# Normalised graph aggregation with a residual, then top-two mixture-of-experts feed-forward

A Trainium2 kernel in raw Bass, and a series of changes to it. Each change is traced through the code, then its result is given.

The kernel normalises node rows, gathers them along edges, sums them per destination window with matmuls, adds the sums into `acc`, applies a linear layer and a gate, and routes each node to two experts. The routed nodes are processed in two sets, in tiles of `T` = 256 rows. For each tile the pool engine gathers rows and their expert weights into `yg`, the tensor engine transposes them into `ps_y` and runs the expert matmuls, the scalar engine applies Gelu and carries the weights through `w_next` and `w_now`, and the vector engine splits operands into high and low parts and scales the result in `ost`. The pool then adds `ost` into `out` by accumulating indirect DMA. Each engine has its own instruction stream, and explicit semaphore counts order every buffer that is shared between them.

## The inputs

The reference program's inputs, by name, type and shape:

~~~text
x: float32 [3125, 256]
src: int32 [53125]
dst: int32 [53125]
edge_weight: float32 [53125]
L0_gnn_weight: float32 [256, 256]
L0_gnn_bias: float32 [256]
L0_ffn_Wg: float32 [256, 8]
L0_ffn_bg: float32 [8]
L0_ffn_W1: float32 [8, 256, 1024]
L0_ffn_b1: float32 [8, 1024]
L0_ffn_W2: float32 [8, 1024, 256]
L0_ffn_b2: float32 [8, 256]
~~~

## The kernel

This version passes the check below. Parts that the changes do not touch are left out, as marked.

~~~python
import concourse.bass as bass
from concourse import mybir
from contextlib import ExitStack
PAD_ROWS = 256
CHUNK_BLOCKS = ((4, 3, 3, 2), (5, 6, 2))
class Order:
    def __init__(self, eng, sem):
        self.eng, self.sem, self.n = eng, sem, 0
    def mark(self, ins):
        self.n += 1
        ins.then_inc(self.sem, 1)
        return self.n
    def need(self, n):
        self.eng.wait_ge(self.sem, n)
    def own(self, ins):
        self.need(self.mark(ins))
class EdgeSems:
    def __init__(self, sem, name, ring):
        self.idx = sem(f"s_{name}_idx")
        self.window = sem(f"s_{name}_window")
        self.used = sem(f"s_{name}_used")
        self.acc = sem(f"s_{name}_acc")
        self.gathered = [sem(f"s_{name}_gathered{k}") for k in range(ring)]
class Chunk:
    def __init__(self, index, first_block, blocks, rows):
        self.index, self.first, self.blocks, self.nodes = index, first_block * rows, blocks, blocks * rows
        self.a, self.z = first_block, first_block + blocks
class NodeSet:
    def __init__(self, index, chunks, tile, experts):
        self.index, self.chunks = index, chunks
        self.first_block, self.blocks = chunks[0].a, chunks[-1].z - chunks[0].a
        self.nodes = sum(c.nodes for c in chunks)
        self.max_tiles = (2 * self.nodes - experts) // tile + experts
# ... lines 34 to 44 left out
class SetSems:
    def __init__(self, sem, s, halves):
        def own(what):
            return sem(f"s{s.index}_{what}")
        self.route = own("route")
        self.tile_in = [own(f"tile_in{h}") for h in range(halves)]
        self.tile_t, self.tile_w, self.y_hi, self.y_split = map(own, ("tile_t", "tile_w", "y_hi", "y_split"))
        self.hidden, self.gelu, self.h_hi, self.h_split = map(own, ("hidden", "gelu", "h_hi", "h_split"))
        self.result, self.biased, self.staged, self.index = map(own, ("result", "biased", "staged", "index"))
        self.added = [own(f"added{h}") for h in range(halves)]
def gnn_moe_layer(nc, x, src, dst, edge_w, w_gnn, b_gnn, w_gate, b_gate, w1, b1, w2, b2, out):
    f32, f32r, i32 = mybir.dt.float32, mybir.dt.float32r, mybir.dt.int32
    ACT, ALU, AX = mybir.ActivationFunctionType, mybir.AluOpType, mybir.AxisListType
    N, D = x.shape
    E = src.shape[0]
    X = w_gate.shape[1]
    H = w1.shape[2]
    KD, KH = D // 128, H // 128
    EPS = 1e-5
    NEG = -3.0e38
    P, NB, CB = 125, 25, 5
    NC = NB // CB
    assert P * NB == N
    PA = 112
    T = 256
    TH = T // 128
    NQ = KH // 2
    SC = 1024
    STEPS = KD * H // SC
    assert PAD_ROWS == T and KD * H == KH * D
    GT, WIN = 4, 64
    GE = GT * 128
    NG = -(-E // GE)
    NP = NG // 2
    RING = 2 * GT
    assert NP * 2 == NG
    LAST = E - (NG - 1) * GE
    NWIN = -(-N // WIN)
    CHUNKS = []
# ... lines 84 to 86 left out
    SETS = [NodeSet(0, CHUNKS[:L0], T, X), NodeSet(1, CHUNKS[L0:], T, X)]
    BM = max(s.blocks for s in SETS)
    CM = max(c.blocks for c in CHUNKS)
    TPE = -(-max(s.nodes for s in SETS) // T)
    CAP = TH * TPE
    NH = X * CAP
    NHP = NH + 2 * TH
    NT = max(s.max_tiles for s in SETS) + 2
    DY = D + X
    assert CHUNKS[-1].z == NB
    RB = 3
    COMPLETE = [-(-((c.first + c.nodes) * E * 100 // N + 36 * 2 * GE) // (200 * GE)) for c in CHUNKS[:-1]] + [NP]
    DURING = 2
    U0 = COMPLETE[L0 - 1] + DURING
    UMAX = max(U0 + SETS[0].max_tiles, NP) + 2
    REST = 8
    assert NP - REST + 1 >= COMPLETE[L0] and NP - REST + 5 >= COMPLETE[-2]
    xn_d = nc.dram_tensor("xn_d", (N, D), f32, kind="Internal").ap()
    y_d = [nc.dram_tensor(f"y{s.index}_d", (s.nodes, DY), f32, kind="Internal").ap() for s in SETS]
    def by_partition(a, blocks):
        return a.rearrange("(p b) d -> p b d", b=blocks)
    def of_chunk(a, c, first=0):
        return by_partition(a[c.first - first:c.first - first + c.nodes, :], c.blocks)
    def flat(a):
        return a.rearrange("p a b -> p (a b)")
    SPANS = ((0, PA), (PA, P))
    with ExitStack() as ctx:
        def sb(name, shape, dt=f32, stack=ctx):
            return stack.enter_context(nc.sbuf_tensor(name, shape, dt))
        def pb(name, shape):
            return ctx.enter_context(nc.psum_tensor(name, shape, f32))
        def sem(name):
            return ctx.enter_context(nc.semaphore(name))
# ... lines 120 to 154 left out
        G = sb("G", [128, RING, D])
        S = sb("S", [128, RING, WIN])
        xr = sb("xr", [P, 2, CM, D])
        yr = sb("yr", [P, 2, CM, DY])
        yt_sb = sb("yt_sb", [128, 2, KD, P])
        bn = sb("bn", [P, NB, 6])
# ... lines 161 to 168 left out
        SHX = 4
# ... lines 170 to 185 left out
        def weight_parts(k):
            return [sb(f"{n}_{k}", shape, f32r) for n, shape in
                    (("w1_hi", [128, KD, H]), ("w1_lo", [128, KD, H]), ("w2_hi", [128, KH, D]), ("w2_lo", [128, KH, D]))]
# ... lines 189 to 201 left out
        h_lo = sb("h_lo", [128, KH, T], f32r)
        yg = sb("yg", [128, TH, DY])
        w_next, w_now = (sb(n, [128, TH, X]) for n in ("w_next", "w_now"))
        y_hi = sb("y_hi", [128, KD, T], f32r)
        y_lo = sb("y_lo", [128, KD, T], f32r)
# ... lines 207 to 231 left out
        def split_steps(x, which):
            w1_hi, w1_lo, w2_hi, w2_lo = parts[x % 2]
            raw, hi, lo = (w1_raw, w1_hi, w1_lo) if which == 1 else (w2_raw, w2_hi, w2_lo)
            raw, hi, lo = (flat(a[:, :, :]) for a in (raw, hi, lo))
            return [(raw[:, c:c + SC], hi[:, c:c + SC], lo[:, c:c + SC]) for c in range(0, KD * H, SC)]
        STEPS_OF = []
# ... lines 238 to 241 left out
        def steps_of(c):
            return [step for step in STEPS_OF if step[1] is c]
        def cut_of(eng, i):
            a = eng.value_load(cuts_i[0:1, 0, i:i + 1], min_val=0, max_val=UMAX - 2)
            z = eng.value_load(cuts_i[0:1, 0, i + 1:i + 2], min_val=0, max_val=UMAX - 2)
            return a, z, eng.value_load(cuts_i[0:1, 1, i:i + 1], min_val=0, max_val=UMAX - 2)
# ... lines 248 to 255 left out
            def edge_rows(to, a, done, fill):
                sp.dma_start(to[0:NG - 1, :], a[0:full].rearrange("(g j) -> g j", j=GE)).then_inc(done, 16)
                sp.dma_start(to[NG - 1:NG, 0:LAST], a[full:E].rearrange("(g j) -> g j", g=1)).then_inc(done, 16)
                if fill:
                    sp.dma_start(to[NG - 1:NG, LAST:GE],
                                 a[E - (GE - LAST):E].rearrange("(g j) -> g j", g=1)).then_inc(done, 16)
# ... lines 262 to 278 left out
            def load_weights(x):
                if x:
                    sp.wait_ge(s_split1, STEPS * x)
                sp.dma_start(w1_raw[:, :, :], w1[x % X].rearrange("(k p) h -> p k h", p=128)).then_inc(s_raw1, 16)
                if x:
                    sp.wait_ge(s_split2, STEPS * x)
                sp.dma_start(w2_raw[:, :, :], w2[x % X].rearrange("(k p) d -> p k d", p=128)).then_inc(s_raw2, 16)
            def load_x(c):
                for a, z in SPANS:
                    sp.dma_start(xr[a:z, c.index % 2, 0:c.blocks, :], of_chunk(x, c)[a:z, :, :]).then_inc(ch.x[c.index], 16)
# ... lines 289 to 314 left out
        def _(pool):
            own = Order(pool, s_pool).own
            def ramp(to, pattern, base=0, step=0):
                own(pool.iota(to, pattern, base=base, channel_multiplier=step, allow_small_or_imprecise_dtypes=True))
# ... lines 319 to 327 left out
            ramp(iota_mx[:, :], [[1, X]], base=-X)
            ramp(iota_h[:, :], [[1, NH]], base=-NH)
            ramp(tile_no[:, :], [[1, NT]])
            ramp(thr[:, :, :], [[0, X], [T, TPE]])
            ramp(thr_w[:, :], [[WIN, NWIN]])
            ramp(pad_i[:, :], [[128, TH]], base=N, step=1)
            for s in SETS:
                ramp(pad_row[s.index][:, :], [[0, NH // TH], [128, TH]], base=N + 1 - s.chunks[0].first, step=1)
                for c in s.chunks:
                    ramp(node1[s.index][:, c.a - s.first_block:c.z - s.first_block], [[1, c.blocks]],
                         base=c.first - s.chunks[0].first + 1, step=c.blocks)
                own(pool.memset(slot_read[s.index][:, :], 0))
                own(pool.memset(slot_add[s.index][:, :], 0))
            for t in (rel_t, src_t, ew_t):
                own(pool.memset(t[:, NG:2 * UMAX, :], 0))
            own(pool.memset(base_r[:, NG:2 * UMAX], 0.0))
            own(pool.memset(run[:, 0, :], 0.0))
            for c in CHUNKS[:-1]:
                own(pool.memset(chunk_end[:, c.index:c.index + 1], float(c.first + c.nodes)))
            for i in range(REST + 1):
                own(pool.memset(cut_lo[:, i:i + 1], float(NP - REST + i if i else 0)))
            for k in range(2):
                own(pool.memset(scx[k][:, 0:SHX], 0.0))
            own(pool.memset(zeros[:, :, :], 0.0))
            own(pool.memset(acc[:, :, :], 0.0))
            pool.sem_inc(s_const, 1)
            def gather_pair(q, u):
                for h in range(RING // 2):
                    pool.wait_ge(q.idx, u * (RING // 2) + h + 1)
                    pool.sem_inc(s_go, 1)
                    for k in (2 * h, 2 * h + 1):
                        pool.indirect_dma_start(G[:, k, :], None, xn_d,
                                                bass.IndirectOffsetOnAxis(idx_ring[:, k:k + 1], 0)).then_inc(q.gathered[k], 16)
            pool.wait_ge(s_tables, 1)
            n_pre = pool.value_load(before_i[0:1, 0:1], min_val=0, max_val=NWIN)
            pool.wait_ge(s_xn_rows, 32 * NC)
            with pool.If(n_pre):
                with pool.Fori(0, n_pre) as ps:
                    with pool.Fori(0, NP) as i:
                        gather_pair(pre, ps * NP + i)
                pool.wait_ge(pre.acc, n_pre * NG + 2)
            with pool.Fori(0, U0 + 1) as u:
                gather_pair(main, u)
            for s, q in zip(SETS, sems):
                k = s.index
                if k == 0:
                    own(pool.memset(ost[:, :, :], 0.0))
                pool.wait_ge(s_zero_rows, 16)
                for h in range(TH):
                    pool.indirect_dma_start(out, bass.IndirectOffsetOnAxis(pad_i[:, h:h + 1], 0),
                                            zeros[:, h, :], None, compute_op=ALU.add).then_inc(q.added[h], 16)
                pool.wait_ge(q.route, 1)
                for c in s.chunks:
                    pool.wait_ge(ch.stored[c.index], 64)
                def column(tile):
                    return pool.value_load(tile_col[k][0:1, bass.ds(tile, 1)], min_val=0, max_val=NH + TH)
                def gather(col, n):
                    pool.tensor_copy(gat_i[:, :], slot_read[k][:, bass.ds(col, TH)]).then_inc(q.index, 1)
                    pool.wait_ge(q.index, n)
                    pool.sem_inc(s_go, 1)
                    for h in range(TH):
                        pool.indirect_dma_start(yg[:, h, :], None, y_d[k],
                                                bass.IndirectOffsetOnAxis(gat_i[:, h:h + 1], 0)).then_inc(q.tile_in[h], 16)
                gather(column(0), 1)
                pool.wait_ge(q.tile_w, 1)
                gather(column(1), 2)
                for e in range(X):
                    first = pool.value_load(starts[k][0:1, e:e + 1], min_val=e, max_val=s.max_tiles - 1)
                    end = pool.value_load(starts[k][0:1, e + 1:e + 2], min_val=e + 1, max_val=s.max_tiles)
                    with pool.Fori(first, end) as g:
                        col, later = column(g), column(g + 2)
                        pool.wait_ge(q.tile_w, g * 2 + 3)
                        gather(later, g * 2 + 3)
                        if k == 0:
                            gather_pair(main, g + (U0 + 1))
                        for h in range(TH):
                            pool.wait_ge(q.added[h], (g + 1) * 16)
                        pool.tensor_copy(add_i[:, :], slot_add[k][:, bass.ds(col, TH)]).then_inc(q.index, 1)
                        pool.wait_ge(q.index, g * 2 + 4)
                        pool.wait_ge(q.staged, (g + 2) * TH)
                        pool.sem_inc(s_go, 1)
                        for h in range(TH):
                            pool.indirect_dma_start(out, bass.IndirectOffsetOnAxis(add_i[:, h:h + 1], 0),
                                                    ost[:, h, :], None, compute_op=ALU.add).then_inc(q.added[h], 16)
                for h in range(TH):
                    pool.wait_ge(q.added[h], (end + 1) * 16)
                    pool.wait_ge(q.tile_in[h], (end + 2) * 16)
                if k == 0:
                    pool.sem_inc(s_go, 1)
                    pool.wait_ge(s_cuts, 1)
                    n = pool.value_load(cuts_i[0:1, 1, REST:REST + 1], min_val=0, max_val=NP - 1)
                    with pool.If(n):
                        with pool.Fori(end + (U0 + 1), NP) as u:
                            gather_pair(main, u)
        @block.scalar
        def _(act):
            def root(var, done, waited, a, z):
                act.wait_ge(var, waited)
                nc.scalar.activation(sq[:, a:z], ve[:, a:z], ACT.Sqrt).then_inc(done, 1)
            for c in range(NC + 1):
                if c < NC:
                    root(s_var, s_root, c + 1, c * CB, (c + 1) * CB)
                if c >= 1:
                    act.wait_ge(s_scale, c)
                    for b in range((c - 1) * CB, c * CB):
                        nc.scalar.activation(xn_sb[:, b, :], x_sb[:, b, :], ACT.Identity, bias=nmr[:, b:b + 1],
                                             scale=rstd[:, b:b + 1]).then_inc(s_xn, 1)
            src_v = flat(src_t[:, :, :])
            def numbers(q, u, i, j):
                for h in (2 * j, 2 * j + 1):
                    act.wait_ge(q.used, u * RING + 2 * h + 2)
                    nc.scalar.activation(idx_ring[:, 2 * h:2 * h + 2],
                                         src_v[:, bass.ds(i * RING + 2 * h, 2)], ACT.Copy).then_inc(q.idx, 1)
            def split_high(x, which):
                raw_in, done = ((s_raw1, s_hi1), (s_raw2, s_hi2))[which - 1]
                act.wait_ge(raw_in, 16 * (x + 1))
                for raw, hi, lo in split_steps(x, which):
                    nc.scalar.activation(hi, raw, ACT.Copy).then_inc(done, 1)
            act.wait_ge(s_tables, 1)
            n_pre = act.value_load(before_i[0:1, 0:1], min_val=0, max_val=NWIN)
            with act.If(n_pre):
                with act.Fori(0, n_pre) as ps:
                    with act.Fori(0, NP) as i:
                        for j in range(2):
                            numbers(pre, ps * NP + i, i, j)
                act.wait_ge(pre.acc, n_pre * NG + 2)
                act.sem_inc(s_over, 1)
            for j in range(2):
                numbers(main, 0, 0, j)
            split_high(0, 1)
            split_high(0, 2)
            def group(u, j):
                numbers(main, u + 1, u + 1, j)
            def pair(u):
                group(u, 0)
                group(u, 1)
            def pairs(a, z):
                with act.Fori(a, z) as u:
                    pair(u)
            def normalise(c):
                act.wait_ge(ch.scale, c.index + 1)
                if c.index >= 2:
                    act.wait_ge(ch.stored[c.index - 2], 64)
                for b in range(c.a, c.z):
                    place = (slice(None), c.index % 2, b - c.a, slice(None))
                    nc.scalar.activation(yr[place][:, 0:D], xr[place], ACT.Identity, bias=nmr[:, b:b + 1],
                                         scale=rstd[:, b:b + 1]).then_inc(ch.y, 1)
            def copy_turned(c):
                for b in range(c.a, c.z):
                    act.wait_ge(ch.yt, b + 1)
                    if b >= 2:
                        act.wait_ge(ch.gate, b - 1)
                    nc.scalar.activation(yt_sb[:, b % 2, :, :],
                                         places[b % 2][:, 0:KD * 128].rearrange("q (k p) -> q k p", p=128)[:, :, 0:P],
                                         ACT.Copy).then_inc(ch.yt_sb, 1)
            def chunk_root(c):
                root(ch.var, ch.root, c.index + 1, c.a, c.z)
            def exponential(c):
                act.wait_ge(ch.delta, c.index + 1)
                nc.scalar.activation(ex[:, 0:c.blocks], dl[:, 0:c.blocks], ACT.Exp).then_inc(ch.exp, 1)
            def whole_chunk(c, beside):
                chunk_root(c)
                beside(0)
                normalise(c)
                beside(1)
                copy_turned(c)
                beside(2)
                exponential(c)
                beside(3)
            done = 0
            for c in SETS[0].chunks:
                u = COMPLETE[c.index]
                pairs(done, u)
                whole_chunk(c, lambda n: group(u + n // 2, n % 2))
                done = u + 2
            for s, q in zip(SETS, sems):
                k = s.index
                if k == 1:
                    def rest(i, j=None):
                        a, z, n = cut_of(act, i)
                        with act.If(n):
                            if j is None:
                                pairs(a, z)
                            else:
                                group(a, j)
                    act.wait_ge(s_cuts, 1)
                    rest(0)
                    whole_chunk(s.chunks[0], lambda n: rest(1 + n // 2, n % 2))
                    rest(3)
                    rest(4)
                    whole_chunk(s.chunks[1], lambda n: rest(5 + n // 2, n % 2))
                    rest(7)
                    whole_chunk(s.chunks[2], lambda n: None)
                act.wait_ge(q.route, 1)
                act.wait_ge(s_b1_t, 1)
                def keep_weights(n):
                    act.wait_ge(q.tile_t, n)
                    nc.scalar.activation(w_next[:, :, :], yg[:, :, D:DY], ACT.Copy).then_inc(q.tile_w, 1)
                keep_weights(1)
                for e in range(X):
                    nxt = k * X + e + 1
                    first = act.value_load(starts[k][0:1, e:e + 1], min_val=e, max_val=s.max_tiles - 1)
                    end = act.value_load(starts[k][0:1, e + 1:e + 2], min_val=e + 1, max_val=s.max_tiles)
                    if nxt < len(SETS) * X:
                        if e >= 1:
                            act.wait_ge(q.hidden, first * NQ)
                        split_high(nxt, 1)
                    with act.Fori(first, end) as g:
                        for j in range(NQ):
                            act.wait_ge(q.hidden, g * NQ + j + 1)
                            act.wait_ge(q.h_split, g * NQ + j + 1)
                            for m in range(2):
                                c = 2 * j + m
                                nc.scalar.activation(hf[:, j % 2, m, :], ps_h[:, j % 2, m * T:(m + 1) * T], ACT.Gelu,
                                                     bias=b1_t[:, e * KH + c:e * KH + c + 1]).then_inc(q.gelu, 1)
                        act.wait_ge(q.staged, (g + 1) * TH)
                        act.wait_ge(q.tile_w, g * 2 + 1)
                        nc.scalar.activation(w_now[:, :, :], w_next[:, :, :], ACT.Copy).then_inc(q.tile_w, 1)
                        act.wait_ge(q.tile_w, g * 2 + 2)
                        keep_weights(g + 2)
                        if k == 0:
                            pair(g + U0)
                    if nxt < len(SETS) * X:
                        if e >= 1:
                            act.wait_ge(q.result, first)
                        split_high(nxt, 2)
        @block.tensor
        def _(pe):
            pe.wait_ge(s_const, 1)
            banks = (ps_h[:, 0, :], ps_h[:, 1, :], ps_y[:, :])
            for k, rows in enumerate((e_f, xe_f, we_f)):
                if k < 2:
                    pe.wait_ge(s_rows, k + 1)
                else:
                    pe.wait_ge(s_weights, 32)
                for c in range(GT):
                    last = nc.tensor.transpose(banks[k][:, c * NG:(c + 1) * NG], rows[:, c * 128:(c + 1) * 128],
                                               ident[0:NG, 0:NG])
                last.then_inc(s_cols, 1)
            for k in range(2):
                nc.tensor.transpose(ps_m[0:1, k * 128:k * 128 + NG], base_f[:, 2 * k:2 * k + 1], ident[0:NG, 0:NG])
            pe.wait_ge(s_b1, 16)
            nc.tensor.transpose(ps_b1, b1_in[:, :], ident[0:X * KH, 0:X * KH]).then_inc(s_cols, 1)
            def sum_group(q, u, j):
                pe.wait_ge(q.acc, u * 2 + j + 1)
                for c in range(GT):
                    k = j * GT + c
                    pe.wait_ge(q.window, u * RING + k + 1)
                    pe.wait_ge(q.gathered[k], (u + 1) * 16)
                    for m in range(KD):
                        last = nc.tensor.matmul(ps_agg[:, j, m * WIN:(m + 1) * WIN],
                                                G[:, k, m * 128:(m + 1) * 128], S[:, k, :],
                                                start=(c == 0 and m == 0), stop=(c == GT - 1 and m == KD - 1))
                    last.then_inc(q.used, 1)
            pe.wait_ge(s_tables, 1)
            n_pre = pe.value_load(before_i[0:1, 0:1], min_val=0, max_val=NWIN)
            pe.sem_inc(pre.used, RING)
            pe.sem_inc(main.used, RING)
            with pe.If(n_pre):
                with pe.Fori(0, n_pre) as ps:
                    with pe.Fori(0, NP) as i:
                        for j in range(2):
                            sum_group(pre, ps * NP + i, j)
                pe.wait_ge(pre.acc, n_pre * NG + 2)
            def group(u, j):
                sum_group(main, u, j)
            def pair(u):
                group(u, 0)
                group(u, 1)
            def pairs(a, z):
                with pe.Fori(a, z) as u:
                    pair(u)
            def linear(c):
                pe.wait_ge(main.acc, COMPLETE[c.index] * 2 + 2)
                if c.index:
                    pe.wait_ge(ch.yt_sb, c.a)
                    pe.wait_ge(ch.logits, c.index)
                v = acc[:, :, c.first:c.first + c.nodes].rearrange("q k (p b) -> q k b p", b=c.blocks)
                for b in range(c.a, c.z):
                    if b >= c.a + 2:
                        pe.wait_ge(ch.sum, b - 1)
                    for m in range(KD):
                        last = nc.tensor.matmul(places[b % 2][0:P, 0:D], v[:, m, b - c.a, :], wn_sb[:, m, :],
                                                start=(m == 0), stop=(m == KD - 1))
                    last.then_inc(ch.lin, 1)
            def gate(c, b):
                pe.wait_ge(ch.yt_sb, b + 1)
                for m in range(KD):
                    last = nc.tensor.matmul(ps_gate[:, (b - c.a) * X:(b - c.a + 1) * X], yt_sb[:, b % 2, m, :],
                                            wg_sb[:, m, :], start=(m == 0), stop=(m == KD - 1))
                last.then_inc(ch.gate, 1)
# ... lines 619 to 630 left out
            def ranks(c):
                pe.wait_ge(ch.mask, c.index + 1)
                mk, n = flat(mask[:, 0:c.blocks, :]), c.blocks * X
                nc.tensor.matmul(ps_o[0:P, 1, 0:n], tri[0:P, 0:P], mk, start=True, stop=True)
                nc.tensor.matmul(ps_o[0:P, 1, n:2 * n], ones[0:P, 0:P], mk, start=True, stop=True).then_inc(ch.rank, 1)
            def slots(c):
                for n, _, lo, hi, first, last_ in steps_of(c):
                    pe.wait_ge(ch.onehot, n + 1)
                    for j in range(2):
                        for b in range(hi - lo):
                            last = nc.tensor.matmul(ps_inv, oh_lo[:, n % 2, j, b, :], oh_hi[:, n % 2, j, b, :],
                                                    start=(first and j == 0 and b == 0),
                                                    stop=(last_ and j == 1 and b == hi - lo - 1))
                    last.then_inc(ch.onehot_used, 1)
            def whole_chunk(c, beside):
                linear(c)
                beside(0)
                beside(1)
                turn(c)
                beside(2)
                ranks(c)
                beside(3)
                slots(c)
# ... lines 654 to 661 left out
            for s, q in zip(SETS, sems):
                k = s.index
                if k == 1:
                    def rest(i, j=None):
                        a, z, n = cut_of(pe, i)
                        with pe.If(n):
                            if j is None:
                                pairs(a, z)
                            else:
                                group(a, j)
                    pe.wait_ge(sems[0].biased, end + 1)
                    pe.wait_ge(sems[0].y_split, end + 1)
                    pe.sem_inc(s_over, 1)
                    pe.wait_ge(s_cuts, 1)
# ... lines 676 to 682 left out
                def transpose_tile(n):
                    for h in range(TH):
                        pe.wait_ge(q.tile_in[h], n * 16)
                    for h in range(TH):
                        for m in range(KD):
                            last = nc.tensor.transpose(ps_y[:, m * T + h * 128:m * T + (h + 1) * 128],
                                                       yg[:, h, m * 128:(m + 1) * 128], ident[:, :])
                    last.then_inc(q.tile_t, 1)
                pe.wait_ge(q.route, 1)
                transpose_tile(1)
# ... lines 693 to 695 left out
                for e in range(X):
# ... lines 697 to 701 left out
                    with pe.Fori(first, end) as g:
                        pe.wait_ge(q.y_split, g + 1)
                        for j in range(NQ):
                            pe.wait_ge(q.gelu, (g * NQ + j) * 2 + 2)
# ... lines 706 to 729 left out
        def _(dve):
            order = Order(dve, s_dve)
            own, mark, need = order.own, order.mark, order.need
            V = nc.vector
# ... lines 734 to 750 left out
            def scales(roots, done, waited, a, z):
                dve.wait_ge(roots, waited)
                own(V.reciprocal(nwt[:, a:z], sq[:, a:z]))
                own(V.tensor_tensor(nwt[:, a:z], nwt[:, a:z], ve[:, a:z], ALU.mult))
                own(V.tensor_tensor(nwt[:, a:z], nwt[:, a:z], sq[:, a:z], ALU.add))
                own(V.tensor_scalar(nwt[:, a:z], nwt[:, a:z], 0.5, None, ALU.mult))
                own(V.reciprocal(rstd[:, a:z], nwt[:, a:z]))
                V.scalar_tensor_tensor(out=nmr[:, a:z], in0=mv[:, a:z, 0], scalar=-1.0, in1=rstd[:, a:z],
                                       op0=ALU.mult, op1=ALU.mult).then_inc(done, 1)
# ... lines 760 to 798 left out
            def windows(q, u, i, j):
                dve.wait_ge(q.used, u * RING + (j + 1) * GT)
                for k in range(j * GT, (j + 1) * GT):
                    t = bass.ds(i * RING + k, 1)
                    V.tensor_scalar(S[:, k, :], iota_w[:, 0:WIN], rel_v[:, t], ew_v[:, t],
                                    ALU.is_equal, ALU.mult).then_inc(q.window, 1)
            def add_group(q, u, i, j):
                base = dve.value_load(base_i[0:1, bass.ds(i * 2 + j, 1)], min_val=0, max_val=N)
                dve.wait_ge(q.used, (u + 1) * RING + (j + 1) * GT)
                dve.wait_ge(q.acc, u * 2 + j + 2)
                to = acc[:, :, bass.ds(base, WIN)]
                V.tensor_tensor(to, to, ps_agg[:, j, 0:KD * WIN].rearrange("q (k w) -> q k w", k=KD),
                                ALU.add).then_inc(q.acc, 1)
            def split_low(x, which):
                high, done = ((s_hi1, s_split1), (s_hi2, s_split2))[which - 1]
                for n, (raw, hi, lo) in enumerate(split_steps(x, which)):
                    dve.wait_ge(high, STEPS * x + n + 1)
                    V.tensor_tensor(lo, raw, hi.bitcast(f32), ALU.subtract).then_inc(done, 1)
# ... lines 817 to 839 left out
            def group(u, j):
                add_group(main, u, u, j)
                windows(main, u + 1, u + 1, j)
            def pair(u):
                group(u, 0)
                group(u, 1)
            def pairs(a, z):
                with dve.Fori(a, z) as u:
                    pair(u)
            def bias(c):
                dve.wait_ge(ch.x[c.index], 32)
                place = xr[:, c.index % 2, 0:c.blocks, :]
                own(V.tensor_tensor(place, place, bias_bc[0:P, :].unsqueeze(1).to_broadcast([P, c.blocks, D]), ALU.add))
# ... lines 853 to 867 left out
            def chunk_scales(c):
                scales(ch.root, ch.scale, c.index + 1, c.a, c.z)
            def bc(a, n):
                return a.unsqueeze(2).to_broadcast([P, n, X])
            def bx(a, n):
                return a.unsqueeze(1).to_broadcast([P, n, X])
            def choose(logit, j, n):
                v, cnd = logit[:, 0:n, :], cand[:, 0:n, :]
                own(V.tensor_reduce(top[:, j, 0:n], v, AX.X, ALU.max))
                own(V.tensor_tensor(cnd, v, bc(top[:, j, 0:n], n), ALU.is_equal))
                own(V.scalar_tensor_tensor(out=cnd, in0=cnd, scalar=float(-X), in1=bx(iota_x[0:P, :], n),
                                           op0=ALU.mult, op1=ALU.add))
                own(V.tensor_reduce(ich[:, j, 0:n], cnd, AX.X, ALU.min))
                own(V.tensor_tensor(oh[:, j, 0:n, :], bx(iota_mx[0:P, :], n), bc(ich[:, j, 0:n], n), ALU.is_equal))
# ... lines 882 to 893 left out
            def weigh(c):
# ... lines 895 to 901 left out
                own(V.tensor_tensor(cand[:, 0:n, :], oh[:, 1, 0:n, :], bc(gw[:, 1, 0:n], n), ALU.mult))
                V.tensor_tensor(yr[:, c.index % 2, 0:n, D:DY], wsum[:, 0:n, :], cand[:, 0:n, :], ALU.add).then_inc(ch.weights, 1)
            def place(c):
                n, a = c.blocks, c.a - SETS[c.index >= L0].first_block
# ... lines 906 to 937 left out
            def whole_chunk(c, beside):
                residual(c)
                beside(0)
                chunk_scales(c)
                beside(1)
                choices(c)
                beside(2)
                weigh(c)
                place(c)
                beside(3)
            done = 0
            for c in SETS[0].chunks:
                u = COMPLETE[c.index]
                pairs(done, u)
                if c.index == 0:
                    dve.wait_ge(s_small, 16 * 5)
                    bias(c)
                whole_chunk(c, lambda n: group(u + n // 2, n % 2))
                if c.index + 1 < L0:
                    bias(CHUNKS[c.index + 1])
                done = u + 2
            for s, q in zip(SETS, sems):
                k, B = s.index, s.blocks
                if k == 1:
                    def rest(i, j=None):
                        a, z, n = cut_of(dve, i)
                        with dve.If(n):
                            if j is None:
                                pairs(a, z)
                            else:
                                group(a, j)
                    own(V.tensor_scalar(cuts[:, 2, 0:1], starts[0][:, X:X + 1], float(U0), None, ALU.add))
                    own(V.tensor_scalar(cuts[:, 0, :], cut_lo[:, :], cuts[:, 2, 0:1], None, ALU.max))
                    own(V.tensor_tensor(cuts[:, 1, 0:REST], cuts[:, 0, 1:REST + 1], cuts[:, 0, 0:REST], ALU.subtract))
                    own(V.tensor_scalar(cuts[:, 1, REST:REST + 1], cuts[:, 2, 0:1], -1.0, float(NP - 1), ALU.mult, ALU.add))
                    own(V.tensor_scalar(cuts[:, 1, REST:REST + 1], cuts[:, 1, REST:REST + 1], 0.0, None, ALU.max))
                    own(V.tensor_copy(cuts_i[:, :, :], cuts[:, 0:2, :]))
                    dve.sem_inc(s_cuts, 1)
                    c0, c1, c2 = s.chunks
                    bias(c0)
                    rest(0)
                    whole_chunk(c0, lambda n: rest(1 + n // 2, n % 2))
                    bias(c1)
                    rest(3)
                    rest(4)
                    whole_chunk(c1, lambda n: rest(5 + n // 2, n % 2))
                    bias(c2)
                    rest(7)
                    whole_chunk(c2, lambda n: None)
                own(V.tensor_tensor(cmp[:, :, :], thr[0:P, :, :], run[:, B, :].unsqueeze(2).to_broadcast([P, X, TPE]), ALU.is_lt))
                own(V.tensor_reduce(tl[:, :], cmp[:, :, :], AX.X, ALU.add))
                own(V.tensor_scalar(scx[0][:, SHX:SHX + X], tl[:, :], 1.0, None, ALU.max))
                V.tensor_scalar(short[:, :], scx[0][0:1, SHX:SHX + X], float(-TH), float(CAP), ALU.mult, ALU.add)
                cx, step = 0, 1
                while step < X:
                    a, b = scx[cx], scx[1 - cx]
                    own(V.tensor_tensor(b[:, SHX:SHX + X], a[:, SHX:SHX + X], a[:, SHX - step:SHX + X - step], ALU.add))
                    cx, step = 1 - cx, step * 2
                V.tensor_copy(starts[k][:, :], scx[cx][0:1, SHX - 1:SHX + X])
                own(V.tensor_tensor(grid[:, :, :], tile_no[:, :].unsqueeze(1).to_broadcast([1, X, NT]),
                                    scx[cx][0:1, SHX:SHX + X].unsqueeze(2).to_broadcast([1, X, NT]), ALU.is_ge))
                own(V.tensor_tensor(grid[:, :, :], grid[:, :, :], short[:, :].unsqueeze(2).to_broadcast([1, X, NT]), ALU.mult))
                own(V.tensor_reduce(tcol[:, :], grid[:, :, :].rearrange("p x n -> p n x"), AX.X, ALU.add))
                V.scalar_tensor_tensor(out=tile_col[k][:, :], in0=tile_no[:, :], scalar=float(TH), in1=tcol[:, :],
                                       op0=ALU.mult, op1=ALU.add)
                dve.wait_ge(ch.onehot_used, steps_of(s.chunks[-1])[-1][0] + 1)
                own(V.scalar_tensor_tensor(out=padz[:, :], in0=ps_inv, scalar=0.0, in1=pad_row[k][:, :],
                                           op0=ALU.is_equal, op1=ALU.mult))
                V.tensor_scalar(slot_read[k][:, 0:NH], ps_inv, -1.0, 0.0, ALU.add, ALU.max)
                own(V.scalar_tensor_tensor(out=slot_add[k][:, 0:NH], in0=padz[:, :], scalar=float(s.chunks[0].first - 1),
                                           in1=ps_inv, op0=ALU.add, op1=ALU.add))
                dve.sem_inc(q.route, 1)
                def split_tile(n):
                    t = flat(y_hi[:, :, :])
                    dve.wait_ge(q.tile_t, n)
                    V.tensor_copy(t, ps_y[:, :]).then_inc(q.y_hi, 1)
                    dve.wait_ge(q.y_hi, n)
                    V.tensor_tensor(flat(y_lo[:, :, :]), ps_y[:, :], t.bitcast(f32), ALU.subtract).then_inc(q.y_split, 1)
                dve.sem_inc(q.staged, TH)
                split_tile(1)
                for e in range(X):
                    nxt = k * X + e + 1
                    first = dve.value_load(starts[k][0:1, e:e + 1], min_val=e, max_val=s.max_tiles - 1)
                    end = dve.value_load(starts[k][0:1, e + 1:e + 2], min_val=e + 1, max_val=s.max_tiles)
                    if nxt < len(SETS) * X:
                        split_low(nxt, 1)
                    with dve.Fori(first, end) as g:
                        for j in range(NQ):
                            h_in = hf[:, j % 2, :, :]
                            js = slice(2 * j, 2 * j + 2)
                            dve.wait_ge(q.gelu, (g * NQ + j) * 2 + 6)
                            V.tensor_copy(h_hi[:, js, :], h_in).then_inc(q.h_hi, 1)
                            dve.wait_ge(q.h_hi, g * NQ + j + 1)
                            V.tensor_tensor(h_lo[:, js, :], h_in, h_hi[:, js, :].bitcast(f32),
                                            ALU.subtract).then_inc(q.h_split, 1)
                        split_tile(g + 2)
                        if k == 0:
                            pair(g + U0)
                        dve.wait_ge(q.result, g + 1)
                        for h in range(TH):
                            dve.wait_ge(q.added[h], (g + 1) * 16)
                        V.tensor_tensor(ost[:, :, :], ps_o[:, :, 0:D],
                                        b2_bc[:, e, :].unsqueeze(1).to_broadcast([128, TH, D]), ALU.add).then_inc(q.biased, 1)
                        dve.wait_ge(q.biased, g + 2)
                        dve.wait_ge(q.tile_w, g * 2 + 2)
                        for h in range(TH):
                            V.tensor_scalar(ost[:, h, :], ost[:, h, :], w_now[:, h, e:e + 1], None,
                                            ALU.mult).then_inc(q.staged, 1)
                    if nxt < len(SETS) * X:
                        split_low(nxt, 2)
_INS = ["x", "src", "dst", "edge_weight", "L0_gnn_weight", "L0_gnn_bias", "L0_ffn_Wg", "L0_ffn_bg",
        "L0_ffn_W1", "L0_ffn_b1", "L0_ffn_W2", "L0_ffn_b2"]
def kernel(**inputs):
    import numpy as np
    import concourse.bacc as bacc
    from concourse.bass_utils import run_bass_kernel_spmd
    nc = bacc.Bacc("TRN2", target_bir_lowering=False, num_devices=1)
    arrays, args = {}, []
    for name in _INS:
        a = np.ascontiguousarray(inputs[name])
        arrays[f"in_{name}"] = a
        args.append(nc.dram_tensor(f"in_{name}", a.shape, mybir.dt.from_np(a.dtype), kind="ExternalInput").ap())
    nodes, features = inputs["x"].shape
    args.append(nc.dram_tensor("result", (nodes + PAD_ROWS, features), mybir.dt.float32, kind="ExternalOutput").ap())
    gnn_moe_layer(nc, *args)
    run = run_bass_kernel_spmd(nc, [arrays], core_ids=[0])
    return run.results[0]["result"][:nodes]
~~~

## The check

Each version is built for the chip and then run in the instruction-level simulator with its race detector on. The run must end, and the outputs must be finite and agree with the reference within bounds. A version can fail by a data race (a PSUM bank conflict among them), a semaphore race, a deadlock, NaN or inf, wrong values, a read of memory that it has not written, or a refusal by the build. The simulator fills memory that was never written with NaN and refuses most reads of bytes that still belong to an earlier tile.

## Change 1, to the kernel above

~~~diff
--- before.py
+++ after.py
@@ -389,14 +389,14 @@
                         pool.indirect_dma_start(yg[:, h, :], None, y_d[k],
                                                 bass.IndirectOffsetOnAxis(gat_i[:, h:h + 1], 0)).then_inc(q.tile_in[h], 16)
                 gather(column(0), 1)
-                pool.wait_ge(q.tile_w, 1)
+                pool.wait_ge(q.y_split, 1)
                 gather(column(1), 2)
                 for e in range(X):
                     first = pool.value_load(starts[k][0:1, e:e + 1], min_val=e, max_val=s.max_tiles - 1)
                     end = pool.value_load(starts[k][0:1, e + 1:e + 2], min_val=e + 1, max_val=s.max_tiles)
                     with pool.Fori(first, end) as g:
                         col, later = column(g), column(g + 2)
-                        pool.wait_ge(q.tile_w, g * 2 + 3)
+                        pool.wait_ge(q.y_split, g + 2)
                         gather(later, g * 2 + 3)
                         if k == 0:
                             gather_pair(main, g + (U0 + 1))
@@ -520,10 +520,6 @@
                     whole_chunk(s.chunks[2], lambda n: None)
                 act.wait_ge(q.route, 1)
                 act.wait_ge(s_b1_t, 1)
-                def keep_weights(n):
-                    act.wait_ge(q.tile_t, n)
-                    nc.scalar.activation(w_next[:, :, :], yg[:, :, D:DY], ACT.Copy).then_inc(q.tile_w, 1)
-                keep_weights(1)
                 for e in range(X):
                     nxt = k * X + e + 1
                     first = act.value_load(starts[k][0:1, e:e + 1], min_val=e, max_val=s.max_tiles - 1)
@@ -540,11 +536,6 @@
                                 c = 2 * j + m
                                 nc.scalar.activation(hf[:, j % 2, m, :], ps_h[:, j % 2, m * T:(m + 1) * T], ACT.Gelu,
                                                      bias=b1_t[:, e * KH + c:e * KH + c + 1]).then_inc(q.gelu, 1)
-                        act.wait_ge(q.staged, (g + 1) * TH)
-                        act.wait_ge(q.tile_w, g * 2 + 1)
-                        nc.scalar.activation(w_now[:, :, :], w_next[:, :, :], ACT.Copy).then_inc(q.tile_w, 1)
-                        act.wait_ge(q.tile_w, g * 2 + 2)
-                        keep_weights(g + 2)
                         if k == 0:
                             pair(g + U0)
                     if nxt < len(SETS) * X:
@@ -1010,6 +1001,7 @@
                 def split_tile(n):
                     t = flat(y_hi[:, :, :])
                     dve.wait_ge(q.tile_t, n)
+                    V.tensor_copy(w_next[:, :, :], yg[:, :, D:DY]).then_inc(q.tile_w, 1)
                     V.tensor_copy(t, ps_y[:, :]).then_inc(q.y_hi, 1)
                     dve.wait_ge(q.y_hi, n)
                     V.tensor_tensor(flat(y_lo[:, :, :]), ps_y[:, :], t.bitcast(f32), ALU.subtract).then_inc(q.y_split, 1)
@@ -1022,6 +1014,9 @@
                     if nxt < len(SETS) * X:
                         split_low(nxt, 1)
                     with dve.Fori(first, end) as g:
+                        dve.wait_ge(q.tile_w, g * 2 + 1)
+                        dve.wait_ge(q.staged, (g + 1) * TH)
+                        V.tensor_copy(w_now[:, :, :], w_next[:, :, :]).then_inc(q.tile_w, 1)
                         for j in range(NQ):
                             h_in = hf[:, j % 2, :, :]
                             js = slice(2 * j, 2 * j + 2)
@@ -1039,7 +1034,6 @@
                         V.tensor_tensor(ost[:, :, :], ps_o[:, :, 0:D],
                                         b2_bc[:, e, :].unsqueeze(1).to_broadcast([128, TH, D]), ALU.add).then_inc(q.biased, 1)
                         dve.wait_ge(q.biased, g + 2)
-                        dve.wait_ge(q.tile_w, g * 2 + 2)
                         for h in range(TH):
                             V.tensor_scalar(ost[:, h, :], ost[:, h, :], w_now[:, h, e:e + 1], None,
                                             ALU.mult).then_inc(q.staged, 1)
~~~

The change moves the copies into `w_next` and `w_now` from the scalar engine to the vector engine and makes the pool wait on `y_split` instead of `tile_w` before refilling `yg`. Two things are to be checked: whether `y_split` reaching its count implies that the copy out of `yg` has finished, and whether `w_now` is fully written before the final `V.tensor_scalar` reads it without a `tile_w` wait.

In `split_tile(n)` the vector engine waits for `tile_t` at n, which the last transpose of `yg` raises. It then issues the copy from `yg` into `w_next`, the `y_hi` copy, `dve.wait_ge(q.y_hi, n)`, and the subtraction that raises `y_split`. The Trainium skill's PSUM page gives VectorE a strict FIFO queue, so the awaited `y_hi` copy runs behind the `w_next` copy. Both readers of `yg` are therefore done at `y_split` n: 1 before the second gather, `g + 2` before gather g + 3.

In trip g the copy into `w_now` waits for `tile_w` at `g * 2 + 1` (one from `split_tile(1)`, two per earlier trip) and `staged` at `(g + 1) * TH` (the preset `TH`, plus `TH` per earlier trip). So `w_next` is complete and the old `w_now` has been read. Then come the `h_hi` copies, `split_tile(g + 2)` and the bias add, which `dve.wait_ge(q.biased, g + 2)` awaits. The skill's VectorE page says that a semaphore or one intervening op removes a stale same-engine read. The scaling reads a finished `w_now`.

Verdict: it passes the check.

Result: the version passed the check.

## Change 2, on top of change 1

~~~diff
--- before.py
+++ after.py
@@ -389,7 +389,7 @@
                         pool.indirect_dma_start(yg[:, h, :], None, y_d[k],
                                                 bass.IndirectOffsetOnAxis(gat_i[:, h:h + 1], 0)).then_inc(q.tile_in[h], 16)
                 gather(column(0), 1)
-                pool.wait_ge(q.y_split, 1)
+                pool.wait_ge(q.tile_w, 1)
                 gather(column(1), 2)
                 for e in range(X):
                     first = pool.value_load(starts[k][0:1, e:e + 1], min_val=e, max_val=s.max_tiles - 1)
~~~

The change makes the pool wait for `tile_w` at 1, rather than `y_split` at 1, before it issues the second gather into `yg`. Two things are to be checked: whether `tile_w` at 1 implies that every read of the first tile in `yg` has finished, and whether `ps_y` keeps the first tile until `split_tile(1)` has made its last read.

The first tile in `yg` has two kinds of reader: the transposes in `transpose_tile(1)` and the vector engine's copy into `w_next` in `split_tile(1)`. The last transpose carries `last.then_inc(q.tile_t, 1)`, and the Trainium skill's TensorE page says that matmuls complete in program order, so `tile_t` at 1 covers them all. The `w_next` copy waits for that and raises `tile_w` to 1. The next raiser, the copy into `w_now`, itself waits for `tile_w` at 1, so the first count can belong only to the `w_next` copy. At 1, both kinds of reader are done.

The remaining work of `split_tile(1)` is the `y_hi` copy and the subtraction, and both read `ps_y`, not `yg`. The second gather writes `yg` and the pool's index tile `gat_i`, not `ps_y`; the first gather has finished with `gat_i`, because the transposes waited for its `tile_in` counts. The tensor engine opens its tile loop with `pe.wait_ge(q.y_split, g + 1)`, which is 1 in trip 0, and the subtraction raises that count on its completion. A transpose in the loop therefore overwrites `ps_y` only after the last read, and the early gather harms nothing.

Verdict: it passes the check.

Result: the version passed the check.

## Change 3, on top of change 1

~~~diff
--- before.py
+++ after.py
@@ -396,10 +396,10 @@
                     end = pool.value_load(starts[k][0:1, e + 1:e + 2], min_val=e + 1, max_val=s.max_tiles)
                     with pool.Fori(first, end) as g:
                         col, later = column(g), column(g + 2)
+                        if k == 0:
+                            gather_pair(main, g + (U0 + 1))
                         pool.wait_ge(q.y_split, g + 2)
                         gather(later, g * 2 + 3)
-                        if k == 0:
-                            gather_pair(main, g + (U0 + 1))
                         for h in range(TH):
                             pool.wait_ge(q.added[h], (g + 1) * 16)
                         pool.tensor_copy(add_i[:, :], slot_add[k][:, bass.ds(col, TH)]).then_inc(q.index, 1)
@@ -1014,9 +1014,6 @@
                     if nxt < len(SETS) * X:
                         split_low(nxt, 1)
                     with dve.Fori(first, end) as g:
-                        dve.wait_ge(q.tile_w, g * 2 + 1)
-                        dve.wait_ge(q.staged, (g + 1) * TH)
-                        V.tensor_copy(w_now[:, :, :], w_next[:, :, :]).then_inc(q.tile_w, 1)
                         for j in range(NQ):
                             h_in = hf[:, j % 2, :, :]
                             js = slice(2 * j, 2 * j + 2)
~~~

The change places `gather_pair` ahead of the `y_split` wait and the tile gather in the pool's loop, and removes the vector engine's copy into `w_now` with its two waits. Two things are to be checked: whether `gather_pair` can finish without depending on the gather now behind it, and whether `w_now` holds the current tile's weights when the scaling of `ost` reads it.

`gather_pair(main, g + (U0 + 1))` waits for `main.idx`, which the scalar engine raises in `pair(g + U0)` of trip g. Its `numbers` waits for `main.used`, raised as the tensor engine sums pair g + U0, whose rows the pool gathered in the previous trip or before the loop. The tile gather now behind it is number g + 3, while `split_tile(g + 2)` in trip g needs only gather g + 2. The first place closes no circle.

`w_now` is read by `V.tensor_scalar(ost[:, h, :], ost[:, h, :], w_now[:, h, e:e + 1], None, ALU.mult)`. In the version it starts from, its one writer is `V.tensor_copy(w_now[:, :, :], w_next[:, :, :])` at the top of the vector loop, and that line is deleted. `split_tile` still fills `w_next`, but nothing carries it across.

In trip 0 of set 0 the scaling passes `dve.wait_ge(q.biased, g + 2)`, which vouches for the bias add into `ost` and not for `w_now`, and reads a `w_now` that this version never wrote. On a chip the rows would be scaled by leftover bytes.

Verdict: it reads memory that it has not written, or goes out of bounds.

Result: the version read memory that it had not written, or went out of bounds.

~~~text
RuntimeError: Attempt to read data for sbuf tensor w_now (id: 117) accessed memory that's potentially conflicting with
  - e_f (line 115, 
~~~

## Change 4, on top of change 1

~~~diff
--- before.py
+++ after.py
@@ -396,7 +396,7 @@
                     end = pool.value_load(starts[k][0:1, e + 1:e + 2], min_val=e + 1, max_val=s.max_tiles)
                     with pool.Fori(first, end) as g:
                         col, later = column(g), column(g + 2)
-                        pool.wait_ge(q.y_split, g + 2)
+                        pool.wait_ge(q.tile_w, g * 2 + 3)
                         gather(later, g * 2 + 3)
                         if k == 0:
                             gather_pair(main, g + (U0 + 1))
~~~

The change makes the pool's loop wait for `tile_w` at `g * 2 + 3`, rather than `y_split` at `g + 2`, before the next gather into `yg`. Two things are to be checked: whether that count is reached only after the transposes and the `w_next` copy have read `yg`, and whether `ps_y` is overwritten only after `split_tile(g + 2)` has finished reading it.

In the version it starts from, every increment of `tile_w` comes from the vector engine: one from `split_tile(1)`, then in each trip one from the copy into `w_now` and one from the `w_next` copy in `split_tile(g + 2)`. Through trip g that makes 1 + 2(g + 1) = `g * 2 + 3`. The next raiser, the `w_now` copy of trip g + 1, waits for this same count, so the pool's wait passes only when the `w_next` copy of `split_tile(g + 2)` has completed. That copy follows `dve.wait_ge(q.tile_t, n)` with n = g + 2, so the transposes have read `yg` too. Gather g + 3 overwrites a tile with no reader left.

`split_tile(g + 2)` may still be reading `ps_y`, which the gather does not touch. The tensor engine enters trip g + 1 through `pe.wait_ge(q.y_split, g + 1)`, whose value there is g + 2, raised by the subtraction that reads `ps_y` last. After the final trip of set 0, `pe.wait_ge(sems[0].y_split, end + 1)` guards `ps_y` for set 1. No transpose arrives early.

Verdict: it passes the check.

Result: the version passed the check.

## Change 5, to the kernel above

~~~diff
--- before.py
+++ after.py
@@ -396,7 +396,7 @@
                     end = pool.value_load(starts[k][0:1, e + 1:e + 2], min_val=e + 1, max_val=s.max_tiles)
                     with pool.Fori(first, end) as g:
                         col, later = column(g), column(g + 2)
-                        pool.wait_ge(q.tile_w, g * 2 + 3)
+                        pool.wait_ge(q.y_split, g + 2)
                         gather(later, g * 2 + 3)
                         if k == 0:
                             gather_pair(main, g + (U0 + 1))
~~~

The change makes the pool's loop wait for `y_split` at `g + 2`, rather than `tile_w` at `g * 2 + 3`, before the next gather into `yg`. Two things are to be checked: whether the transposes that read `yg` have finished once `y_split` reaches that count, and whether the copy in `keep_weights(g + 2)` has finished reading `yg` before the gather writes it.

`y_split` is raised by the subtraction in the vector engine's `split_tile(n)`, behind `dve.wait_ge(q.tile_t, n)`. `tile_t` comes from the last transpose of that tile. At `g + 2` the transposes of tile count g + 2 have therefore read `yg`, and the first place holds.

`yg` has a second reader, the scalar engine's `keep_weights(g + 2)`, which copies `yg[:, :, D:DY]` into `w_next` and raises `tile_w` to `g * 2 + 3`. It stands behind the Gelu activations, the `staged` wait and the copy into `w_now`. Between `tile_t` and `y_split` the vector engine waits only for its own `y_hi`; its `tile_w` wait comes after `split_tile(g + 2)` and asks only for `g * 2 + 2`.

In trip 0 the vector engine can raise `y_split` to 2 while the scalar engine is still at its copy into `w_now`. The pool, which has seen `tile_w` only at 1, then starts gather 3, and its DMA writes `yg` with no order against the read in `keep_weights(2)`. Weights of a later tile can enter `w_next`.

Verdict: it fails with a data race.

Result: the version failed with a data race.

~~~text
RaceCondition: Single-core race (core 0)
WRITE(yg) without proper synchronization with prior op READ(yg) which is Activation instruction #195, but this WRITE is only synchronized with Activation instructions through #193. The current op is SDMA packets on SWDGE queue 0 (qPoolDynamic) engines 0,1,2,3,4,5,6,7,8,9,10,11,12,13,14,15 (#238 on engine 0).
Prior Instruction I-3048 : ACT Activation wait:S[s0_tile_t]>=R[Activation_tmp_3045] out=[dt.float32@w_next_set:[[16, 128], [1, 16]]] in=[dt.float32@yg_set+256:[[528, 128], [264, 2], [1, 8]], 0, 1, 0] func=ActivationFunctionType.Copy  update:S[s0_tile_w]++1
[cut]
~~~
